# Splitting the 32-wide block inversion into two independently chained column halves, with first-trip weight-split and layer-norm work moved to other points of the Vector engine's program

A Trainium2 kernel in raw Bass, reviewed for correctness before it was run.

## The reference

~~~python
import numpy as np
import jax
import jax.numpy as jnp
def _softmax(x, axis=-1):
    return jax.nn.softmax(x, axis=axis)
def _gelu(x):
    return jax.nn.gelu(x, approximate=True)
def _silu(x):
    return jax.nn.silu(x)
def _sigmoid(x):
    return jax.nn.sigmoid(x)
def _layernorm(x, axis=-1, eps=1e-05):
    m = jnp.mean(x, axis=axis, keepdims=True)
    v = jnp.var(x, axis=axis, keepdims=True)
    return (x - m) / jnp.sqrt(v + eps)
def _scatter_add(tgt, idx, src, axis=0):
    return tgt.at[idx].add(src)
def _segment_sum(src, seg, n):
    return jax.ops.segment_sum(src, seg, n)
kernel_name = 'mk_prb_d1_jaxref_r4_9ba0bd'
def setup_inputs(seed: int=0):
    np.random.seed(seed)
    _w = jnp.asarray
    def _L0_attn_setup():
        import jax, jax.numpy as jnp
        import numpy as np
        B, T, HIDDEN = (2, 1024, 512)
        NUM_HEADS, HEAD_K, HEAD_V = (6, 64, 128)
        KEY_DIM, VALUE_DIM = (NUM_HEADS * HEAD_K, NUM_HEADS * HEAD_V)
        CONV_K, CHUNK, EPS = (4, 64, 1e-05)
        def short_conv(x, w):
            K = w.shape[1]
            xp = jnp.pad(x, ((0, 0), (K - 1, 0), (0, 0)))
            y = sum((xp[:, i:i + x.shape[1], :] * w[:, i] for i in range(K)))
            return jax.nn.silu(y)
        def l2norm(x):
            return x * jax.lax.rsqrt(jnp.sum(x * x, -1, keepdims=True))
        def _step(S, xs):
            qt, kt, vt, gt, bt = xs
            S = S * jnp.exp(gt)[..., None, None]
            pred = jnp.einsum('bhk,bhkv->bhv', kt, S)
            delta = (vt - pred) * bt[..., None]
            S = S + jnp.einsum('bhk,bhv->bhkv', kt, delta)
            return (S, jnp.einsum('bhk,bhkv->bhv', qt, S))
        def _chunk(S, xs):
            return jax.lax.scan(_step, S, xs)
        _chunk_ckpt = jax.checkpoint(_chunk)
        def gated_delta_rule(q, k, v, g, beta):
            b, t, h, dk = q.shape
            dv = v.shape[-1]
            q = l2norm(q) * dk ** (-0.5)
            k = l2norm(k)
            nc = t // CHUNK
            def to_scan(x):
                x = x.reshape(b, nc, CHUNK, *x.shape[2:])
                return jnp.moveaxis(x, 0, 2)
            xs = tuple(map(to_scan, (q, k, v, g, beta)))
            S0 = jnp.zeros((b, h, dk, dv), q.dtype)
            _, o = jax.lax.scan(_chunk_ckpt, S0, xs)
            return jnp.moveaxis(o, 2, 0).reshape(b, t, h, dv)
        key = jax.random.key(seed)
        ks = jax.random.split(key, 14)
        def lin(k, fi, fo):
            return jax.random.normal(k, (fi, fo), jnp.float32) / np.sqrt(fi)
        A = jax.random.uniform(ks[11], (NUM_HEADS,), minval=0.001, maxval=16.0)
        dt = jnp.exp(jax.random.uniform(ks[12], (NUM_HEADS,)) * (np.log(0.1) - np.log(0.001)) + np.log(0.001))
        dt = jnp.clip(dt, 0.0001)
        return {'hidden_states': jax.random.normal(ks[0], (B, T, HIDDEN), jnp.float32), 'Wq': lin(ks[1], HIDDEN, KEY_DIM), 'Wk': lin(ks[2], HIDDEN, KEY_DIM), 'Wv': lin(ks[3], HIDDEN, VALUE_DIM), 'Wa': lin(ks[4], HIDDEN, NUM_HEADS), 'Wb': lin(ks[5], HIDDEN, NUM_HEADS), 'Wg': lin(ks[6], HIDDEN, VALUE_DIM), 'Wo': lin(ks[7], VALUE_DIM, HIDDEN), 'conv_wq': jax.random.normal(ks[8], (KEY_DIM, CONV_K), jnp.float32) / np.sqrt(CONV_K), 'conv_wk': jax.random.normal(ks[9], (KEY_DIM, CONV_K), jnp.float32) / np.sqrt(CONV_K), 'conv_wv': jax.random.normal(ks[10], (VALUE_DIM, CONV_K), jnp.float32) / np.sqrt(CONV_K), 'A_log': jnp.log(A), 'dt_bias': dt + jnp.log(-jnp.expm1(-dt)), 'norm_weight': jnp.ones((HEAD_V,), jnp.float32)}
    _L0_attn_in = _L0_attn_setup()
    def _L0_ffn_setup():
        import jax, jax.numpy as jnp
        import numpy as np
        HIDDEN = 512
        INTER = 2048
        COMPRESSION = 128.9
        def _n_ctrl(out_size, in_size):
            return max(16, int(out_size * in_size / COMPRESSION))
        def _catmull_rom_grid(n_ctrl, n_samples):
            t = np.linspace(0.0, n_ctrl - 1.0, n_samples, dtype=np.float64)
            i = np.clip(np.floor(t).astype(np.int64), 0, n_ctrl - 2)
            f = (t - i).astype(np.float32)
            idx = np.stack([np.clip(i + k, 0, n_ctrl - 1) for k in (-1, 0, 1, 2)], axis=0)
            return (jnp.asarray(idx.astype(np.int32)), jnp.asarray(f))
        def spline_reconstruct(control_points, out_size, in_size):
            n = out_size * in_size
            idx, f = _catmull_rom_grid(control_points.shape[0], n)
            p0, p1, p2, p3 = (control_points[idx[0]], control_points[idx[1]], control_points[idx[2]], control_points[idx[3]])
            f2 = f * f
            f3 = f2 * f
            w = 0.5 * (2.0 * p1 + (p2 - p0) * f + (2.0 * p0 - 5.0 * p1 + 4.0 * p2 - p3) * f2 + (3.0 * p1 - p0 - 3.0 * p2 + p3) * f3)
            return w.reshape(out_size, in_size)
        key = jax.random.key(seed)
        k0, k1, k2, k3 = jax.random.split(key, 4)
        hidden_states = jax.random.normal(k0, (4, 512, HIDDEN), dtype=jnp.float32)
        gate_cp = jax.random.normal(k1, (_n_ctrl(INTER, HIDDEN),), dtype=jnp.float32) * 0.02
        up_cp = jax.random.normal(k2, (_n_ctrl(INTER, HIDDEN),), dtype=jnp.float32) * 0.02
        down_cp = jax.random.normal(k3, (_n_ctrl(HIDDEN, INTER),), dtype=jnp.float32) * 0.02
        return {'hidden_states': hidden_states, 'gate_cp': gate_cp, 'up_cp': up_cp, 'down_cp': down_cp}
    _L0_ffn_in = _L0_ffn_setup()
    _d = {'L0_attn_hidden_states': _L0_attn_in['hidden_states'], 'L0_attn_Wq': _L0_attn_in['Wq'], 'L0_attn_Wk': _L0_attn_in['Wk'], 'L0_attn_Wv': _L0_attn_in['Wv'], 'L0_attn_Wa': _L0_attn_in['Wa'], 'L0_attn_Wb': _L0_attn_in['Wb'], 'L0_attn_Wg': _L0_attn_in['Wg'], 'L0_attn_Wo': _L0_attn_in['Wo'], 'L0_attn_conv_wq': _L0_attn_in['conv_wq'], 'L0_attn_conv_wk': _L0_attn_in['conv_wk'], 'L0_attn_conv_wv': _L0_attn_in['conv_wv'], 'L0_attn_A_log': _L0_attn_in['A_log'], 'L0_attn_dt_bias': _L0_attn_in['dt_bias'], 'L0_attn_norm_weight': _L0_attn_in['norm_weight'], 'L0_ffn_gate_cp': _L0_ffn_in['gate_cp'], 'L0_ffn_up_cp': _L0_ffn_in['up_cp'], 'L0_ffn_down_cp': _L0_ffn_in['down_cp']}
    _x0 = _d['L0_attn_hidden_states']
    _d['L0_attn_hidden_states'] = jax.random.normal(jax.random.fold_in(jax.random.key(seed), 1), (1, 2048, 512), dtype=_x0.dtype)
    del _x0
    return _d
def reference(L0_attn_hidden_states, L0_attn_Wq, L0_attn_Wk, L0_attn_Wv, L0_attn_Wa, L0_attn_Wb, L0_attn_Wg, L0_attn_Wo, L0_attn_conv_wq, L0_attn_conv_wk, L0_attn_conv_wv, L0_attn_A_log, L0_attn_dt_bias, L0_attn_norm_weight, L0_ffn_gate_cp, L0_ffn_up_cp, L0_ffn_down_cp):
    def _L0_attn_ref(hidden_states, Wq, Wk, Wv, Wa, Wb, Wg, Wo, conv_wq, conv_wk, conv_wv, A_log, dt_bias, norm_weight):
        import jax, jax.numpy as jnp
        import numpy as np
        B, T, HIDDEN = (2, 1024, 512)
        NUM_HEADS, HEAD_K, HEAD_V = (6, 64, 128)
        KEY_DIM, VALUE_DIM = (NUM_HEADS * HEAD_K, NUM_HEADS * HEAD_V)
        CONV_K, CHUNK, EPS = (4, 64, 1e-05)
        def short_conv(x, w):
            K = w.shape[1]
            xp = jnp.pad(x, ((0, 0), (K - 1, 0), (0, 0)))
            y = sum((xp[:, i:i + x.shape[1], :] * w[:, i] for i in range(K)))
            return jax.nn.silu(y)
        def l2norm(x):
            return x * jax.lax.rsqrt(jnp.sum(x * x, -1, keepdims=True))
        def _step(S, xs):
            qt, kt, vt, gt, bt = xs
            S = S * jnp.exp(gt)[..., None, None]
            pred = jnp.einsum('bhk,bhkv->bhv', kt, S)
            delta = (vt - pred) * bt[..., None]
            S = S + jnp.einsum('bhk,bhv->bhkv', kt, delta)
            return (S, jnp.einsum('bhk,bhkv->bhv', qt, S))
        def _chunk(S, xs):
            return jax.lax.scan(_step, S, xs)
        _chunk_ckpt = jax.checkpoint(_chunk)
        def gated_delta_rule(q, k, v, g, beta):
            b, t, h, dk = q.shape
            dv = v.shape[-1]
            q = l2norm(q) * dk ** (-0.5)
            k = l2norm(k)
            nc = t // CHUNK
            def to_scan(x):
                x = x.reshape(b, nc, CHUNK, *x.shape[2:])
                return jnp.moveaxis(x, 0, 2)
            xs = tuple(map(to_scan, (q, k, v, g, beta)))
            S0 = jnp.zeros((b, h, dk, dv), q.dtype)
            _, o = jax.lax.scan(_chunk_ckpt, S0, xs)
            return jnp.moveaxis(o, 2, 0).reshape(b, t, h, dv)
        b, t, _ = hidden_states.shape
        q = short_conv(hidden_states @ Wq, conv_wq).reshape(b, t, NUM_HEADS, HEAD_K)
        k = short_conv(hidden_states @ Wk, conv_wk).reshape(b, t, NUM_HEADS, HEAD_K)
        v = short_conv(hidden_states @ Wv, conv_wv).reshape(b, t, NUM_HEADS, HEAD_V)
        beta = jax.nn.sigmoid(hidden_states @ Wb)
        g = -jnp.exp(A_log) * jax.nn.softplus(hidden_states @ Wa + dt_bias)
        o = gated_delta_rule(q, k, v, g, beta)
        gate = (hidden_states @ Wg).reshape(b, t, NUM_HEADS, HEAD_V)
        o = o * jax.lax.rsqrt(jnp.mean(o * o, -1, keepdims=True) + EPS) * norm_weight
        o = o * jax.nn.silu(gate)
        return o.reshape(b, t, VALUE_DIM) @ Wo
    def _L0_ffn_ref(hidden_states, gate_cp, up_cp, down_cp):
        import jax, jax.numpy as jnp
        import numpy as np
        HIDDEN = 512
        INTER = 2048
        COMPRESSION = 128.9
        def _n_ctrl(out_size, in_size):
            return max(16, int(out_size * in_size / COMPRESSION))
        def _catmull_rom_grid(n_ctrl, n_samples):
            t = np.linspace(0.0, n_ctrl - 1.0, n_samples, dtype=np.float64)
            i = np.clip(np.floor(t).astype(np.int64), 0, n_ctrl - 2)
            f = (t - i).astype(np.float32)
            idx = np.stack([np.clip(i + k, 0, n_ctrl - 1) for k in (-1, 0, 1, 2)], axis=0)
            return (jnp.asarray(idx.astype(np.int32)), jnp.asarray(f))
        def spline_reconstruct(control_points, out_size, in_size):
            n = out_size * in_size
            idx, f = _catmull_rom_grid(control_points.shape[0], n)
            p0, p1, p2, p3 = (control_points[idx[0]], control_points[idx[1]], control_points[idx[2]], control_points[idx[3]])
            f2 = f * f
            f3 = f2 * f
            w = 0.5 * (2.0 * p1 + (p2 - p0) * f + (2.0 * p0 - 5.0 * p1 + 4.0 * p2 - p3) * f2 + (3.0 * p1 - p0 - 3.0 * p2 + p3) * f3)
            return w.reshape(out_size, in_size)
        gate_w = spline_reconstruct(gate_cp, INTER, HIDDEN)
        up_w = spline_reconstruct(up_cp, INTER, HIDDEN)
        down_w = spline_reconstruct(down_cp, HIDDEN, INTER)
        gate = jnp.einsum('bsh,ih->bsi', hidden_states, gate_w)
        up = jnp.einsum('bsh,ih->bsi', hidden_states, up_w)
        inter = jax.nn.silu(gate) * up
        return jnp.einsum('bsi,hi->bsh', inter, down_w)
    x = L0_attn_hidden_states
    xn = _layernorm(x, axis=-1)
    x = x + _L0_attn_ref(xn, L0_attn_Wq, L0_attn_Wk, L0_attn_Wv, L0_attn_Wa, L0_attn_Wb, L0_attn_Wg, L0_attn_Wo, L0_attn_conv_wq, L0_attn_conv_wk, L0_attn_conv_wv, L0_attn_A_log, L0_attn_dt_bias, L0_attn_norm_weight) + _L0_ffn_ref(xn, L0_ffn_gate_cp, L0_ffn_up_cp, L0_ffn_down_cp)
    return x
_drawn_inputs = setup_inputs
def setup_inputs(seed=0):
    import zlib
    import numpy as np
    out = dict(_drawn_inputs(seed))
    spreads = {'L0_attn_norm_weight': (1.0, 0.2)}
    factors = {}
    for name, (base, spread) in spreads.items():
        noise = np.random.default_rng([zlib.crc32(name.encode()), seed]).standard_normal(out[name].shape)
        drawn = base * np.exp(spread * noise) if base else spread * noise
        out[name] = jnp.asarray(drawn.astype(out[name].dtype))
    for name, factor in factors.items():
        out[name] = (out[name] * factor).astype(out[name].dtype)
    return out
~~~

## The kernel before

This version passed the check below.

Parts that the change does not touch are left out, as marked.

~~~python
import concourse.bass as bass
from concourse import mybir
from contextlib import ExitStack
import numpy as np
F32 = mybir.dt.float32
F16 = mybir.dt.float16
BF16 = mybir.dt.bfloat16
U8 = mybir.dt.uint8
ALU = mybir.AluOpType
ACT = mybir.ActivationFunctionType
T_ALL, D = 2048, 512
HB = D // 128
ST = 512
NST = T_ALL // ST
CH = 128
NCH = ST // CH
NH, DK, DV = 6, 64, 128
NPAIR = NH // 2
KD, VD = NH * DK, NH * DV
TAPS = 4
NQK = 2 * KD // 128
NV = VD // 128
NBLK = NQK + NV
WCOLS = 2 * KD + 2 * VD
EPS = 1e-5
INTER = 2048
IB = INTER // 128
SUB = 32
NSUB = CH // SUB
NINST = NSUB * NCH * NH
W_SCALE = 64.0
NCP = max(16, int(INTER * D / 128.9))
NCOL = INTER * D // 128
NCR = NCOL // 128
HALF = NH // 2 * 128
NSTG = 4
KQ_HEADS = ((0, 2), (1, 3), (4,), (5,))
# ... lines 38 to 53 left out
class At:
# ... lines 55 to 59 left out
    def idx(self):
        return self.off if self.reg is None else self.reg + self.off
    def first(self):
        return self.reg is None and self.off == 0
class Steps:
    def __init__(self, per):
        self.per, self.n = per, 0
    def start(self, at):
        assert self.n in (0, self.per), (self.n, self.per)
        self.at, self.n = at, 0
    def next(self):
        self.n += 1
        return self.at.val(self.per, self.n)
# ... lines 73 to 109 left out
class Preparation:
# ... lines 111 to 136 left out
    def parts(self, i):
        P = self.P
# ... lines 139 to 148 left out
    def load_piece(self, eng, i):
        if i >= NSTG:
            eng.wait_ge(self.lo_done, self.count(i - NSTG))
        if i < len(self.pieces):
            w, c0, _ = self.pieces[i]
            src = w.rearrange("(b p) n -> p b n", p=128)[:, :, c0:c0 + 384]
        else:
            h0 = 3 * (i - len(self.pieces))
            src = self.A.Wo.rearrange("(h p) n -> p h n", p=128)[:, h0:h0 + 3, :]
        eng.dma_start(self.parts(i)[0], src).then_inc(self.staged[i % NSTG], 16)
    def load_decay_weights(self, sp):
        sp.dma_start(self.ab_stage[:, :, 0:NH], self.A.Wa.rearrange("(b p) n -> p b n", p=128)).then_inc(self.ab_in, 16)
# ... lines 161 to 171 left out
    SMALL = 16 * (2 + 2 * NPAIR + 3)
# ... lines 173 to 180 left out
    def gather_control_points(self, sp):
        scr, runs = self.scr, self.A.runs
        sp.wait_ge(self.padded, 12 * 16)
        for c0, c1, j0 in runs:
            src = bass.AP(tensor=scr.pad.tensor, offset=scr.pad.offset + j0,
                          ap=[[NCP + 3, 3], [1, 5], [1, c1 - c0]])
            sp.dma_start(scr.ctrl[:, :, c0:c1], src, allow_slow_non_contiguous=c1 - c0 == 1).then_inc(self.gathered, 16)
        sp.wait_ge(self.gathered, 16 * len(runs))
        for m in range(3):
# ... lines 190 to 200 left out
    def piece_high(self, act, i):
        act.wait_ge(self.staged[i % NSTG], 16 * (i // NSTG + 1))
        src, hi, _ = self.parts(i)
        if i == len(self.pieces):
# ... lines 205 to 209 left out
    def decay_rates(self, act):
        P = self.P
# ... lines 212 to 215 left out
    def decay_weights_low(self, dve):
        dve.wait_ge(self.hi_done, 3)
        self.nc.vector.scalar_tensor_tensor(out=self.P.wab_lo[:], in0=self.ab_stage[:], scalar=W_SCALE, in1=self.P.wab_hi[:],
                                            op0=ALU.mult, op1=ALU.subtract).then_inc(self.lo_done, 1)
    def piece_low(self, dve, i):
        dve.wait_ge(self.hi_done, self.count(i))
        src, hi, lo = self.parts(i)
        scale = W_SCALE if i < len(self.pieces) else self.nw_s[:]
        self.nc.vector.scalar_tensor_tensor(out=lo, in0=src, scalar=scale, in1=hi,
                                            op0=ALU.mult, op1=ALU.subtract).then_inc(self.lo_done, 1)
    def spline_coefficients(self, dve):
        nc, ctrl, co, t1, t2, dcf, dsp = self.nc, self.ctrl, self.co, self.t1, self.t2, self.dcf, self.dsp
        step = [0]
        def link(ins):
            step[0] += 1
            ins.then_inc(self.sp_step, 1)
            dve.wait_ge(self.sp_step, step[0])
        dve.wait_ge(self.small_in, self.SMALL)
        link(nc.vector.tensor_scalar(self.frac1, self.frac, -1.0, None, ALU.add))
# ... lines 235 to 265 left out
        stt(out=dsp[:, :, 1, :, :, :].rearrange(whole), in0=dcf[:].rearrange(whole), scalar=W_SCALE,
            in1=dsp[:, :, 0, :, :, :].rearrange(whole), op0=ALU.mult, op1=ALU.subtract).then_inc(self.coef_lo, 1)
    def constants(self, pool):
        P, const_made = self.P, self.const_made
        n = [0]
        def made(ins):
            n[0] += 1
            ins.then_inc(const_made, 1)
            pool.wait_ge(const_made, n[0])
        g = self.nc.gpsimd
        made(g.memset(P.ident[:], 0.0))
# ... lines 277 to 295 left out
def attend(nc, A, scr, P, nst=NST):
    uses, per = bank_uses()
    with ExitStack() as ctx:
        def sb(name, shape, dt=F32):
            return ctx.enter_context(nc.sbuf_tensor(name, shape, dt))
        def sem(name):
            return ctx.enter_context(nc.semaphore(name))
        NCHH = NCH * NH
        xb = sb("xb", [128, NCH, D])
        x_hi = sb("x_hi", [128, HB, ST], F16)
        x_lo = sb("x_lo", [128, HB, ST], F16)
        raw = sb("raw", [128, 3, ST + TAPS - 1])
        cv = sb("cv", [128, 2, ST])
        kq = sb("kq", [128, NPAIR, 2, ST])
        vT = sb("vT", [128, 3, ST])
        V = sb("V", [128, NCH, NH, DV])
        gate = sb("gate", [128, NCH, VD])
        ktok = sb("ktok", [128, NCH, KD])
        BA = sb("BA", [128, 2, NCHH, CH])
        eg = sb("eg", [128, 2, NH, CH])
        Tbd = sb("Tbd", [128, NCHH, CH])
        W = sb("W", [128, NCHH, CH])
        T1 = sb("T1", [64, 2, NH, 64])
        X2s = sb("X2s", [128, 2, NH, 64])
        og_hi = sb("og_hi", [128, NH, CH], F16)
        og_lo = sb("og_lo", [128, NH, CH], F16)
        xr = sb("xr", [128, 2, D])
        junk = sb("junk", [128, NH, DV], BF16)
        bin_ = sb("bin", [NINST, SUB * SUB])
        tin = sb("tin", [NINST, SUB * SUB])
        tmp = sb("tmp", [NINST, 256])
        mv = sb("mv", [128, NCH, 2])
        stats = sb("stats", [128, NCH, 6])
        rstd = sb("rstd", [128, NCH])
        ln_d = sb("ln_d", [128, NCH])
        ab = sb("ab", [128, NCH, 2 * NH])
        z, az, nb, e1, ln1, beta, g = (sb(n, [128, NCH, NH]) for n in ("z", "az", "nb", "e1", "ln1", "beta", "g"))
        eb = sb("eb", [128, NCH, NH])
        sums = sb("sums", [128, 4 * NCHH])
        rk2, cj, eq, nk, gam, ngam, suf, ks = (sb(n, [128, NCHH]) for n in
                                               ("rk2", "cj", "eq", "nk", "gam", "ngam", "suf", "ks"))
        gC = sb("gC", [128, NCH, NPAIR])
        ss = sb("ss", [128, 2, NH])
        t6 = sb("t6", [128, 2, NH])
        rn = sb("rn", [128, 2, NH])
        rb = BA[:, 0, :, :]
        Rr, U = rb[:, 0:NH, :], rb[:, NH:2 * NH, :]
        O = rb[:, 2 * NH:4 * NH, :].rearrange("p (r h) d -> p r h d", r=2)
        sq = BA[:, 1, :, :].rearrange("p (n a) c -> p n (a c)", n=NQK)
        E, gm = eg[:, 0], eg[:, 1]
        tap_products = (eg[:].rearrange("p a h c -> p (a h c)").rearrange("p (t n) -> p t n", t=TAPS - 1), xb[:, 0:TAPS - 1, :])
        bank = [ctx.enter_context(nc.psum_tensor(f"bank{i}", [128, 512], F32)) for i in range(8)]
# ... lines 348 to 351 left out
        ab_ready, ab_exp, ab_ln, g_ready = sem("ab_ready"), sem("ab_exp"), sem("ab_ln"), sem("g_ready")
        dve_step, t32_step = sem("dve_step"), sem("t32_step")
        halo_used, raw_ready, cv_ready, silu_done, sq_ready = (
            sem("halo_used"), sem("raw_ready"), sem("cv_ready"), sem("silu_done"), sem("sq_ready"))
# ... lines 356 to 384 left out
        def _(pe):
            def claim(u, s):
# ... lines 387 to 389 left out
                return bank[b], full[b]
            def split_product(out, w_hi, w_lo, x_hi_, x_lo_, swap, first=True, last=True):
                todo = ((w_hi, x_hi_), (w_hi, x_lo_), (w_lo, x_hi_))
                for i, (w, xx) in enumerate(todo):
# ... lines 394 to 605 left out
            pe.wait_ge(prep.lo_done, 9)
            with pe.Fori(0, nst - 1) as r:
                s, b = At(r, 1), At(r, 0)
                for c in range(NCH):
                    recur(b, c)
                    if c == 1:
                        ln_transposes(s, range(0, NCH // 2))
                    if c == 2:
                        ln_transposes(s, range(NCH // 2, NCH))
                decay_products(s)
                outputs_end(b, lambda n: block_products(s, n))
                local(s, range(2, NQK))
            b = At(None, nst - 1)
            for c in range(NCH):
                recur(b, c)
            outputs_end(b, lambda n: None)
        @block.vector
        def _(dve):
            steps = Steps(DVE_STEPS)
            t32 = Steps(T32_STEPS)
            v = nc.vector
            def ln_moments(s):
                dve.wait_ge(x_in, s.val(16, 16))
                for t in range(NCH):
                    v.bn_stats(stats[:, t, :], xb[:, t, :]).then_inc(ln_step, 1)
                dve.wait_ge(ln_step, s.val(LN_STEPS, NCH))
                def link_ln(ins, n):
                    ins.then_inc(ln_step, 1)
                    dve.wait_ge(ln_step, s.val(LN_STEPS, NCH + n))
                link_ln(v.tensor_tensor(mv[:, :, 0], stats[:, :, 1], stats[:, :, 4], ALU.add), 1)
                link_ln(v.tensor_tensor(ln_d[:], stats[:, :, 1], stats[:, :, 4], ALU.subtract), 2)
                link_ln(v.tensor_tensor(mv[:, :, 1], stats[:, :, 2], stats[:, :, 5], ALU.add), 3)
                link_ln(v.tensor_scalar(mv[:, :, 0], mv[:, :, 0], 0.5, None, ALU.mult), 4)
                link_ln(v.tensor_tensor(ln_d[:], ln_d[:], ln_d[:], ALU.mult), 5)
                link_ln(v.tensor_scalar(mv[:, :, 1], mv[:, :, 1], 1.0 / D, EPS, ALU.mult, ALU.add), 6)
                v.scalar_tensor_tensor(out=mv[:, :, 1], in0=ln_d[:], scalar=0.25, in1=mv[:, :, 1],
                                       op0=ALU.mult, op1=ALU.add).then_inc(ln_stats, 1)
            def ln_apply(s):
                dve.wait_ge(ln_rstd, s.val(1, 1))
                for t in range(NCH):
                    v.tensor_scalar(xb[:, t, :], xb[:, t, :], mv[:, t, 0:1], rstd[:, t:t + 1],
                                    ALU.subtract, ALU.mult).then_inc(xn_ready, 1)
            def xn_parts(s, tiles):
                for t in tiles:
                    ps, d = out_of(("ln", t))
                    dve.wait_ge(xhi_ready, s.val(NCH, t + 1))
                    cols = slice(CH * t, CH * t + CH)
                    v.tensor_tensor(x_lo[:, :, cols], ps[:].rearrange("p (b c) -> p b c", b=HB), x_hi[:, :, cols],
                                    ALU.subtract).then_inc(d, 1)
            def link(ins):
                n = steps.next()
                ins.then_inc(dve_step, 1)
                dve.wait_ge(dve_step, n)
            def decays(s):
# ... lines 660 to 663 left out
                link(v.scalar_tensor_tensor(out=z[:], in0=ab[:, :, 0:NH], scalar=1.0 / W_SCALE,
                                            in1=P.dtb[:].unsqueeze(1).broadcast_to([128, NCH, NH]), op0=ALU.mult, op1=ALU.add))
                link(v.tensor_scalar(nb[:], ab[:, :, NH:2 * NH], -1.0 / W_SCALE, None, ALU.mult))
                v.scalar_tensor_tensor(out=az[:], in0=z[:], scalar=-1.0, in1=z[:], op0=ALU.mult, op1=ALU.max).then_inc(ab_ready, 1)
            def decays_end(s):
# ... lines 669 to 672 left out
                link(v.scalar_tensor_tensor(out=z[:], in0=z[:], scalar=0.0, in1=ln1[:], op0=ALU.max, op1=ALU.add))
                v.tensor_tensor(g[:], z[:], P.nega[:].unsqueeze(1).broadcast_to([128, NCH, NH]), ALU.mult).then_inc(g_ready, 1)
            def convolve(s, blocks):
                for i in range(TAPS):
# ... lines 677 to 711 left out
            def k_tokens(s, c):
                filled(dve, ("ktr", c), s)
                ps, d = out_of(("ktr", c))
                v.tensor_tensor(ktok[:, c, :].rearrange("p (h k) -> p h k", h=NH), ps[:, 0:KD].rearrange("p (h k) -> p h k", h=NH),
                                ks[:, NH * c:NH * c + NH].unsqueeze(2).broadcast_to([128, NH, DK]), ALU.mult).then_inc(d, 1)
            def scores(s, c):
                for hf in range(2):
                    ready(dve, ("D", c, hf), s)
                for p, heads in enumerate(KQ_HEADS):
                    u = ("KQ", c, p)
                    filled(dve, u, s)
                    ps, d = out_of(u)
                    for k, h in enumerate(heads):
                        ins = v.scalar_tensor_tensor(out=BA[:, :, ch(c, h), :],
                                                     in0=ps[:, 256 * k:256 * k + 256].rearrange("p (k c) -> p k c", k=2),
                                                     scalar=cj[:, ch(c, h):ch(c, h) + 1],
                                                     in1=E[:, h, :].unsqueeze(1).broadcast_to([128, 2, CH]),
                                                     op0=ALU.mult, op1=ALU.mult)
                    ins.then_inc(d, 1)
            def invert_blocks(s):
                t32.start(s)
                def chain(ins):
                    n = t32.next()
                    ins.then_inc(t32_step, 1)
                    dve.wait_ge(t32_step, n)
                if not s.first():
                    dve.wait_ge(t_out, s.val(16, 0))
                    dve.wait_ge(tt_out, s.val(16, 0))
                chain(v.memset(tin[:], 0.0))
                chain(v.memset(tin[:, 0:SUB * SUB:SUB + 1], 1.0))
                dve.wait_ge(b_in, s.val(16, 16))
                tv = tin[:].rearrange("p (i c) -> p i c", i=SUB)
                for j in range(SUB - 1):
                    n, m = SUB - 1 - j, j + 1
                    prod = tmp[:, 0:n * m].rearrange("p (i c) -> p i c", i=n)
                    chain(v.tensor_tensor(prod, bin_[:, SUB * j + j + 1:SUB * j + SUB].unsqueeze(2).broadcast_to([NINST, n, m]),
                                          tv[:, j, 0:m].unsqueeze(1).broadcast_to([NINST, n, m]), ALU.mult))
                    chain(v.tensor_tensor(tv[:, j + 1:SUB, 0:m], tv[:, j + 1:SUB, 0:m], prod, ALU.subtract))
                chain(v.tensor_copy(bin_[:].rearrange("p (c i) -> p c i", c=SUB), tin[:].rearrange("p (i c) -> p c i", i=SUB)))
            def heads3(ps):
                return ps[:, 0:HALF].rearrange("p (h d) -> p h d", h=3)
            def heads64(ps, lo_):
                return ps[lo_:lo_ + 64, 0:64 * NH].rearrange("p (h d) -> p h d", h=NH)
            def solve(s):
                dve.wait_ge(v_conv, s.val(NV, NV - 1))
                for k in range(NCH + 3):
                    if k < NCH:
                        for hf in range(2):
                            filled(dve, ("X", k, hf), s)
                            ps, d = out_of(("X", k, hf))
                            v.tensor_tensor(eg[:, k % 2, hf:NH:2, :], heads3(ps),
                                            P.level32[:].unsqueeze(1).broadcast_to([128, 3, CH]), ALU.mult).then_inc(d, 1)
                    c = k - 1
                    if 0 <= c < NCH:
                        filled(dve, ("Y", c), s)
                        ps, d = out_of(("Y", c))
                        v.tensor_tensor(T1[:, c % 2, :, :], Tbd[0:64, NH * c:NH * c + NH, 0:64], heads64(ps, 0),
                                        ALU.subtract).then_inc(d, 1)
                        for hf in range(2):
                            filled(dve, ("Z", c, hf), s)
                            ps, d = out_of(("Z", c, hf))
                            ws = W[:, NH * c + hf:NH * c + NH:2, :]
                            v.tensor_tensor(ws, ws, heads3(ps), ALU.subtract).then_inc(d, 1)
                    c = k - 3
                    if 0 <= c < NCH:
# ... lines 777 to 780 left out
                        w = W[0:64, NH * c:NH * c + NH, 64:128]
                        v.tensor_tensor(w, w, heads64(ps, 0), ALU.subtract).then_inc(d, 1)
            def right_sides(s, c):
                for hf in range(2):
# ... lines 785 to 817 left out
                                                 in1=gate[:, c, DV * h:DV * h + DV], op0=ALU.mult, op1=ALU.mult)
                ins.then_inc(og_ready, 1)
            def og_part(s, c):
                for hf in range(2):
                    dve.wait_ge(oghi_ready, s.val(2 * NCH, 2 * c + hf + 1))
                    ps, d = out_of(("OT", c, hf))
                    hs = slice(hf, NH, 2)
                    v.tensor_tensor(og_lo[:, hs, :], heads3(ps), og_hi[:, hs, :], ALU.subtract).then_inc(d, 1)
            def residual(s, c):
                u = ("WO", c)
                filled(dve, u, s)
                ps, d = out_of(u)
                dve.wait_ge(xr_in[c % 2], s.val(16 * NCH // 2, 16 * (c // 2 + 1)))
                v.scalar_tensor_tensor(out=xr[:, c % 2, :], in0=ps[:], scalar=W_SCALE ** -2, in1=xr[:, c % 2, :],
                                       op0=ALU.mult, op1=ALU.add).then_inc(d, 1)
            def local(s, first):
                for n in range(first, NQK, 2):
                    convolve(s, (n, n + 1))
                token_scales(s)
                for c in range(NCH):
                    scores(s, c)
                    if c < NCH // 2:
                        k_tokens(s, 2 * c)
                        k_tokens(s, 2 * c + 1)
                query_scales(s)
                if s.first():
                    prep.spline_coefficients(dve)
                invert_blocks(s)
                solve(s)
            def recur(b, c, following=None):
                right_sides(b, c)
                if following is not None:
                    ln_moments(following)
                if c >= 1:
                    mean_squares(b, c - 1)
                if c >= 2:
                    residual(b, c - 2)
                if c >= 1:
                    gated(b, c - 1)
                state(b, c)
                if following is not None:
                    ln_apply(following)
                if c >= 1:
                    og_part(b, c - 1)
                outputs(b, c)
            def outputs_end(b):
                mean_squares(b, NCH - 1)
                gated(b, NCH - 1)
                residual(b, NCH - 2)
                og_part(b, NCH - 1)
            s0 = At(None, 0)
            steps.start(s0)
            ln_moments(s0)
            ln_apply(s0)
            for i in range(2):
                prep.piece_low(dve, i)
            prep.decay_weights_low(dve)
            xn_parts(s0, range(NCH))
            prep.piece_low(dve, 2)
            prep.piece_low(dve, 3)
            dve.wait_ge(prep.small_in, prep.SMALL)
            decays(s0)
            dve.wait_ge(prep.nega_ready, 2)
            dve.wait_ge(prep.const_made, CONSTANTS)
            convolve(s0, (0, 1))
            decays_end(s0)
            convolve(s0, (2, 3))
            convolve(s0, (4, 5))
            for i in range(NSTG, 2 * NSTG):
                prep.piece_low(dve, i)
            local(s0, NQK)
            with dve.Fori(0, nst - 1) as r:
                s, b = At(r, 1), At(r, 0)
                steps.start(s)
                recur(b, 0, s)
                recur(b, 1)
                xn_parts(s, range(0, NCH // 2))
                recur(b, 2)
                xn_parts(s, range(NCH // 2, NCH))
                recur(b, 3)
                decays(s)
                outputs_end(b)
                convolve(s, (0, 1))
                residual(b, NCH - 1)
                decays_end(s)
                local(s, 2)
            b = At(None, nst - 1)
            for c in range(NCH):
                recur(b, c)
            outputs_end(b)
            residual(b, NCH - 1)
        @block.scalar
        def _(act):
            sc = nc.scalar
            def xn_high(s, tiles):
                if not s.first() and tiles[0] == 0:
                    act.wait_ge(spilled, s.val(32, 0))
                for t in tiles:
# ... lines 916 to 919 left out
            def decays(s):
# ... lines 921 to 923 left out
                act.wait_ge(ab_exp, s.val(2, 1))
                sc.activation(ln1[:], e1[:], ACT.Ln, bias=P.ones[:, 0:1]).then_inc(ab_ln, 1)
            def gates(s, c, h):
                if not s.first():
# ... lines 928 to 1091 left out
        @block.gpsimd
        def _(pool):
            g_ = nc.gpsimd
            def ln_scale(s):
                pool.wait_ge(ln_stats, s.val(1, 1))
                g_.tensor_tensor(out=rstd[:], in0=mv[:, :, 1], in1=P.mhalf[:, 0:NCH], op=ALU.pow).then_inc(ln_rstd, 1)
            def spill(s):
                for t in (NCH - 2, NCH - 1):
                    ready(pool, ("ln", t), s)
                pool.dma_start(scr.xh[s.idx()], x_hi[:].rearrange("p b c -> p (b c)")).then_inc(spilled, 16)
                pool.dma_start(scr.xl[s.idx()], x_lo[:].rearrange("p b c -> p (b c)")).then_inc(spilled, 16)
            def norm_scale(s, c):
                pool.wait_ge(t6_ready, s.val(NCH, c + 1))
                g_.tensor_tensor(out=rn[:, c % 2, :], in0=t6[:, c % 2, :], in1=P.mhalf[:, 0:NH], op=ALU.pow).then_inc(rn_ready, 1)
            def halo(s, n):
                ready(pool, ("blk", n), s)
                g_.tensor_tensor(out=raw[:, n % 3, 0:TAPS - 1], in0=P.halo[:, n, :], in1=P.zeros[:], op=ALU.add).then_inc(halo_used, 1)
                pool.wait_ge(halo_used, s.val(NBLK, n + 1))
                g_.tensor_tensor(out=P.halo[:, n, :], in0=raw[:, n % 3, ST:ST + TAPS - 1], in1=P.zeros[:], op=ALU.add).then_inc(raw_ready, 1)
            def add_taps(s, n):
                i = n - NQK
                tp, c = tap_products[i % 2], cv[:, n % 2, :]
                pool.wait_ge(taps_ready, s.val(NV, i + 1))
                g_.tensor_tensor(out=c, in0=c, in1=tp[:, 0, :], op=ALU.add).then_inc(tap_step, 1)
                g_.tensor_tensor(out=tp[:, 1, :], in0=tp[:, 1, :], in1=tp[:, 2, :], op=ALU.add).then_inc(tap_step, 1)
                pool.wait_ge(tap_step, s.val(2 * NV, 2 * i + 2))
                g_.tensor_tensor(out=c, in0=c, in1=tp[:, 1, :], op=ALU.add).then_inc(v_conv, 1)
            def square(s, n):
                pool.wait_ge(silu_done, s.val(NBLK, n + 1))
                src = kq[:, n % NPAIR, n // NPAIR, :]
                g_.tensor_tensor(out=square_of(n), in0=src, in1=src, op=ALU.mult).then_inc(sq_ready, 1)
            def masked_g(s, c):
                if c:
                    filled(pool, ("D", c - 1, 1), s)
                g_.tensor_tensor(out=gm[:], in0=P.upto[:].unsqueeze(1).broadcast_to([128, NH, CH]),
                                 in1=g[:, c, :].unsqueeze(2).broadcast_to([128, NH, CH]), op=ALU.mult).then_inc(gm_ready, 1)
            def mask_weights(s, c):
                ready(pool, ("KQ", c, len(KQ_HEADS) - 1), s)
# ... lines 1130 to 1132 left out
            def local(s):
                for n in range(NQK):
                    halo(s, n)
                    if n == 4:
                        pool.wait_ge(g_ready, s.val(1, 1))
                        masked_g(s, 0)
                    if n >= 2:
# ... lines 1140 to 1160 left out
            local(s0)
            pool.wait_ge(prep.coef_out, 12 * 16)
            g_.memset(Tbd[:], 0.0)
            g_.memset(W[:], 0.0).then_inc(prep.cleared, 1)
# ... lines 1165 to 1178 left out
        def _(sp):
# ... lines 1180 to 1195 left out
            def exchange(s):
# ... lines 1197 to 1200 left out
                sp.wait_ge(b_out, s.val(16 * NSUB, 16 * NSUB))
                sp.dma_start(bin_[:], scr.b.rearrange("q c j i -> (q c) (j i)")).then_inc(b_in, 16)
                if s.first():
                    prep.store_coefficients(sp)
                sp.wait_ge(t32_step, s.val(T32_STEPS, T32_STEPS - 1))
                sp.dma_start(scr.t.rearrange("q c i k -> (q c) (i k)"), tin[:]).then_inc(t_out, 16)
                sp.wait_ge(t32_step, s.val(T32_STEPS, T32_STEPS))
                sp.dma_start(scr.tt.rearrange("q c k i -> (q c) (k i)"), bin_[:]).then_inc(tt_out, 16)
                sp.wait_ge(t_out, s.val(16, 16))
                if s.first():
                    sp.wait_ge(prep.cleared, 1)
                for q in range(NSUB):
                    rows = slice(SUB * q, SUB * q + SUB)
                    sp.dma_start(Tbd[rows, :, rows], scr.t[q].rearrange("c i k -> i c k")).then_inc(tbd_in, 16)
                sp.wait_ge(tt_out, s.val(16, 16))
                for q in range(NSUB):
                    rows = slice(SUB * q, SUB * q + SUB)
                    sp.dma_start(W[rows, :, rows], scr.tt[q].rearrange("c k i -> k c i")).then_inc(w_in, 16)
            s0 = At(None, 0)
# ... lines 1220 to 1222 left out
            prep.pad_control_points(sp)
            for i in range(NSTG, 2 * NSTG):
                prep.load_piece(sp, i)
            prep.gather_control_points(sp)
            load_residual(s0, 0)
            load_residual(s0, 1)
            exchange(s0)
            with sp.Fori(0, nst - 1) as r:
                s, b = At(r, 1), At(r, 0)
                load_x(s, b)
                store_all(b)
                exchange(s)
                load_residual(s, 0)
                load_residual(s, 1)
            store_all(At(None, nst - 1))
            for i in range(2):
                sp.wait_ge(y_out[i], 16 * NCH // 2 * nst)
            sp.wait_ge(spilled, 32 * nst)
CONSTANTS = 16
DVE_STEPS = 3 * NQK + 5 + 2
LN_STEPS = NCH + 6
T32_STEPS = 3 + 2 * (SUB - 1)
def feed(nc, A, scr, nst=NST):
    with ExitStack() as ctx:
        def sb(name, shape, dt=F32):
            return ctx.enter_context(nc.sbuf_tensor(name, shape, dt))
        def sem(name):
            return ctx.enter_context(nc.semaphore(name))
        NM = 3
        GC = NCOL // IB
        gu_hi = sb("gu_hi", [128, 2, HB, INTER], F16)
        gu_lo = sb("gu_lo", [128, 2, HB, INTER], F16)
        d_hi = sb("d_hi", [128, IB, D], F16)
        d_lo = sb("d_lo", [128, IB, D], F16)
        x_hi = sb("fx_hi", [128, HB, ST], F16)
        x_lo = sb("fx_lo", [128, HB, ST], F16)
        it_hi = sb("it_hi", [128, IB, ST], F16)
        it_lo = sb("it_lo", [128, IB, ST], F16)
        sg = sb("sg", [128, 2, ST])
        hh = sb("hh", [128, 2, ST])
        yr = sb("yr", [128, 2, D])
        wt = sb("wt", [128, 2, GC])
        knot = sb("knot", [128, 2, GC])
# ... lines 1266 to 1270 left out
        pg = [ctx.enter_context(nc.psum_tensor(f"pg{i}", [128, 512], F32)) for i in range(2)]
        pu = [ctx.enter_context(nc.psum_tensor(f"pu{i}", [128, 512], F32)) for i in range(2)]
        pw = [ctx.enter_context(nc.psum_tensor(f"pw{i}", [128, 512], F32)) for i in range(4)]
        const_in, x_in, y_in, y_out = sem("const_in"), sem("fx_in"), [sem(f"y_in{i}") for i in range(2)], [sem(f"out{i}") for i in range(2)]
        coef_in = [sem(f"coef_in{i}") for i in range(2)]
        poly_made, first_copied, picked, w_hi_made, w_made = (
# ... lines 1277 to 1289 left out
        def by_block(t, m):
            nb = HB if m < 2 else IB
            return t.rearrange("p (o b) -> p b o", b=nb)
        @block.sync
        def _(sp):
# ... lines 1295 to 1305 left out
                    sp.wait_ge(down_read, s.val(NCH, t + 1))
                    sp.dma_start(o_v[s.val(NCH, t)], yr[:, t % 2, :]).then_inc(y_out[t % 2], 16)
            s0 = At(None, 0)
            for i in range(IB):
                load_coef(i)
            store(s0)
            with sp.Fori(0, nst - 1) as r:
                store(At(r, 1))
            for i in range(2):
                sp.wait_ge(y_out[i], 16 * NCH // 2 * nst)
        @block.gpsimd
        def _(pool):
            def load_x(s):
                if not s.first():
                    pool.wait_ge(up_made, s.val(IB, 0))
                pool.dma_start(x_hi[:].rearrange("p b c -> p (b c)"), scr.xh[s.idx()]).then_inc(x_in, 16)
                pool.dma_start(x_lo[:].rearrange("p b c -> p (b c)"), scr.xl[s.idx()]).then_inc(x_in, 16)
            def load_y(s, t):
                if not (s.first() and t < 2):
                    pool.wait_ge(y_out[t % 2], s.val(16 * NCH // 2, 16 * (t // 2)))
                pool.dma_start(yr[:, t % 2, :], y_v[s.idx(), t]).then_inc(y_in[t % 2], 16)
            load_x(At(None, 0))
            for t in range(NCH):
                load_y(At(None, 0), t)
            with pool.Fori(0, nst - 1) as r:
                load_x(At(r, 1))
                for t in range(NCH):
                    load_y(At(r, 1), t)
        @block.tensor
        def _(pe):
            def polynomial(q):
                i, m = q // NM, q % NM
                if m == 0:
                    pe.wait_ge(coef_in[i % 2], 64 * (i // 2 + 1))
                if q >= 2:
                    pe.wait_ge(picked, q - 1)
                for a in range(2):
                    ins = nc.tensor.matmul(pw[2 * (q % 2) + a][:], powers[:], coef[:, i % 2, 2 * m + a, :], start=True, stop=True)
                ins.then_inc(poly_made, 1)
            def gate_up(s, i, m):
                ps, made, read = ((pg[i % 2], gate_made, sg_ready), (pu[i % 2], up_made, h_ready))[m]
                if not (s.first() and i < 2):
                    pe.wait_ge(read, s.val(IB, i - 1))
                for hb in range(HB):
# ... lines 1350 to 1354 left out
            def down(s, t):
                if not (s.first() and t < 2):
                    pe.wait_ge(down_read, s.val(NCH, t - 1))
                ps, tok = pw[t % 2], slice(CH * t, CH * t + CH)
                for i in range(IB):
                    if t == 0 and i in (0, IB - 2, IB - 1):
                        pe.wait_ge(it_ready, s.val(IB, max(i + 1, IB - 2)))
                    nc.tensor.matmul(ps[:], it_hi[:, i, tok], d_hi[:, i, :], start=i == 0, stop=False)
# ... lines 1363 to 1389 left out
        def _(act):
            sc = nc.scalar
            act.dma_start(pow_in[:], A.powers).then_inc(const_in, 16)
            act.dma_start(rows[:], A.rows).then_inc(const_in, 16)
            def first_cubic(q):
                act.wait_ge(poly_made, q + 1)
# ... lines 1396 to 1430 left out
        def _(dve):
# ... lines 1432 to 1442 left out
            def weight_lo(q):
                dve.wait_ge(w_hi_made, q + 1)
                i, m = q // NM, q % NM
                v.tensor_tensor(weight_block(1, m, i), by_block(wt[:, q % 2, :], m), weight_block(0, m, i), ALU.subtract).then_inc(w_made, 1)
            def product(s, i):
                dve.wait_ge(sg_ready, s.val(IB, i + 1))
# ... lines 1449 to 1452 left out
            def inter_lo(s, i):
                dve.wait_ge(hi_ready, s.val(IB, i + 1))
                v.tensor_tensor(it_lo[:, i, :], hh[:, i % 2, :], it_hi[:, i, :], ALU.subtract).then_inc(it_ready, 1)
            def finish(s, t):
                dve.wait_ge(down_made, s.val(NCH, t + 1))
# ... lines 1458 to 1460 left out
            s0 = At(None, 0)
            dve.wait_ge(const_in, 32)
            v.tensor_copy(powers[:], pow_in[:]).then_inc(powers_ready, 1)
            def make(q):
# ... lines 1465 to 1514 left out
def build(nc, A, nst=NST):
    def dram(name, shape, dt=F32):
        return nc.dram_tensor(name, shape, dt, kind="Internal").ap()
    scr = Scratch(dram)
    with ExitStack() as ctx:
        def sb(name, shape, dt=F32):
            return ctx.enter_context(nc.sbuf_tensor(name, shape, dt))
        P = Persistent(sb)
        attend(nc, A, scr, P, nst)
    feed(nc, A, scr, nst)
_INS = dict(x="L0_attn_hidden_states", Wq="L0_attn_Wq", Wk="L0_attn_Wk", Wv="L0_attn_Wv", Wa="L0_attn_Wa",
# ... lines 1526 to 1528 left out
def kernel(**inputs):
# ... lines 1530 to 1534 left out
    aps = {n: nc.dram_tensor(f"in_{n}", a.shape, mybir.dt.from_np(a.dtype), kind="ExternalInput").ap()
           for n, a in arrays.items()}
    out = nc.dram_tensor("out", [1, T_ALL, D], F32, kind="ExternalOutput").ap()
# ... lines 1538 to 1541 left out
~~~

## The change

The forward substitution that inverts the 32×32 diagonal blocks was one strict chain on the Vector engine, with a semaphore wait after every instruction. The new version splits the columns of `tin` into two halves, gives each its own part of `tmp` and its own `done_to` count, and so lets one half's instruction run behind the other's. The change also spreads the last three `piece_low` calls between the first trip's `scores`, and splits the layer-norm statistics into `ln_tile_stats` and `ln_moments` so that each wait falls after other useful work. The feed-forward kernel's Pool loads now wait for its constants.

~~~diff
--- before.py
+++ after.py
@@ -322,9 +322,9 @@
         xr = sb("xr", [128, 2, D])
         junk = sb("junk", [128, NH, DV], BF16)
         bin_ = sb("bin", [NINST, SUB * SUB])
         tin = sb("tin", [NINST, SUB * SUB])
-        tmp = sb("tmp", [NINST, 256])
+        tmp = sb("tmp", [NINST, 5 * SUB * SUB // 16])
         mv = sb("mv", [128, NCH, 2])
         stats = sb("stats", [128, NCH, 6])
         rstd = sb("rstd", [128, NCH])
         ln_d = sb("ln_d", [128, NCH])
@@ -623,12 +623,13 @@
         def _(dve):
             steps = Steps(DVE_STEPS)
             t32 = Steps(T32_STEPS)
             v = nc.vector
-            def ln_moments(s):
+            def ln_tile_stats(s):
                 dve.wait_ge(x_in, s.val(16, 16))
                 for t in range(NCH):
                     v.bn_stats(stats[:, t, :], xb[:, t, :]).then_inc(ln_step, 1)
+            def ln_moments(s):
                 dve.wait_ge(ln_step, s.val(LN_STEPS, NCH))
                 def link_ln(ins, n):
                     ins.then_inc(ln_step, 1)
                     dve.wait_ge(ln_step, s.val(LN_STEPS, NCH + n))
@@ -729,26 +730,40 @@
                                                      op0=ALU.mult, op1=ALU.mult)
                     ins.then_inc(d, 1)
             def invert_blocks(s):
                 t32.start(s)
-                def chain(ins):
-                    n = t32.next()
+                def step(ins):
                     ins.then_inc(t32_step, 1)
-                    dve.wait_ge(t32_step, n)
+                    return t32.next()
                 if not s.first():
                     dve.wait_ge(t_out, s.val(16, 0))
                     dve.wait_ge(tt_out, s.val(16, 0))
-                chain(v.memset(tin[:], 0.0))
-                chain(v.memset(tin[:, 0:SUB * SUB:SUB + 1], 1.0))
+                dve.wait_ge(t32_step, step(v.memset(tin[:], 0.0)))
+                ones = step(v.memset(tin[:, 0:SUB * SUB:SUB + 1], 1.0))
                 dve.wait_ge(b_in, s.val(16, 16))
                 tv = tin[:].rearrange("p (i c) -> p i c", i=SUB)
+                half = SUB // 2
+                done_to = [ones, ones]
                 for j in range(SUB - 1):
-                    n, m = SUB - 1 - j, j + 1
-                    prod = tmp[:, 0:n * m].rearrange("p (i c) -> p i c", i=n)
-                    chain(v.tensor_tensor(prod, bin_[:, SUB * j + j + 1:SUB * j + SUB].unsqueeze(2).broadcast_to([NINST, n, m]),
-                                          tv[:, j, 0:m].unsqueeze(1).broadcast_to([NINST, n, m]), ALU.mult))
-                    chain(v.tensor_tensor(tv[:, j + 1:SUB, 0:m], tv[:, j + 1:SUB, 0:m], prod, ALU.subtract))
-                chain(v.tensor_copy(bin_[:].rearrange("p (c i) -> p c i", c=SUB), tin[:].rearrange("p (i c) -> p c i", i=SUB)))
+                    n = SUB - 1 - j
+                    todo = []
+                    for k in range(2):
+                        c0, c1 = half * k, min(half * (k + 1), j + 1)
+                        if c0 < c1:
+                            prod = tmp[:, half * half * k:half * half * k + n * (c1 - c0)]
+                            todo.append((k, c0, c1, prod.rearrange("p (i c) -> p i c", i=n)))
+                    for k, c0, c1, prod in todo:
+                        dve.wait_ge(t32_step, done_to[k])
+                        done_to[k] = step(v.tensor_tensor(
+                            prod, bin_[:, SUB * j + j + 1:SUB * j + SUB].unsqueeze(2).broadcast_to([NINST, n, c1 - c0]),
+                            tv[:, j, c0:c1].unsqueeze(1).broadcast_to([NINST, n, c1 - c0]), ALU.mult))
+                    for k, c0, c1, prod in todo:
+                        dve.wait_ge(t32_step, done_to[k])
+                        rest = tv[:, j + 1:SUB, c0:c1]
+                        done_to[k] = step(v.tensor_tensor(rest, rest, prod, ALU.subtract))
+                dve.wait_ge(t32_step, done_to[0])
+                dve.wait_ge(t32_step, done_to[1])
+                step(v.tensor_copy(bin_[:].rearrange("p (c i) -> p c i", c=SUB), tv))
             def heads3(ps):
                 return ps[:, 0:HALF].rearrange("p (h d) -> p h d", h=3)
             def heads64(ps, lo_):
                 return ps[lo_:lo_ + 64, 0:64 * NH].rearrange("p (h d) -> p h d", h=NH)
@@ -835,8 +850,10 @@
                     convolve(s, (n, n + 1))
                 token_scales(s)
                 for c in range(NCH):
                     scores(s, c)
+                    if s.first() and c < NSTG - 1:
+                        prep.piece_low(dve, NSTG + 1 + c)
                     if c < NCH // 2:
                         k_tokens(s, 2 * c)
                         k_tokens(s, 2 * c + 1)
                 query_scales(s)
@@ -846,28 +863,31 @@
                 solve(s)
             def recur(b, c, following=None):
                 right_sides(b, c)
                 if following is not None:
-                    ln_moments(following)
+                    ln_tile_stats(following)
                 if c >= 1:
                     mean_squares(b, c - 1)
                 if c >= 2:
                     residual(b, c - 2)
                 if c >= 1:
                     gated(b, c - 1)
                 state(b, c)
                 if following is not None:
-                    ln_apply(following)
+                    ln_moments(following)
                 if c >= 1:
                     og_part(b, c - 1)
                 outputs(b, c)
+                if following is not None:
+                    ln_apply(following)
             def outputs_end(b):
                 mean_squares(b, NCH - 1)
                 gated(b, NCH - 1)
                 residual(b, NCH - 2)
                 og_part(b, NCH - 1)
             s0 = At(None, 0)
             steps.start(s0)
+            ln_tile_stats(s0)
             ln_moments(s0)
             ln_apply(s0)
             for i in range(2):
                 prep.piece_low(dve, i)
@@ -882,10 +902,9 @@
             convolve(s0, (0, 1))
             decays_end(s0)
             convolve(s0, (2, 3))
             convolve(s0, (4, 5))
-            for i in range(NSTG, 2 * NSTG):
-                prep.piece_low(dve, i)
+            prep.piece_low(dve, NSTG)
             local(s0, NQK)
             with dve.Fori(0, nst - 1) as r:
                 s, b = At(r, 1), At(r, 0)
                 steps.start(s)
@@ -1240,9 +1259,9 @@
             sp.wait_ge(spilled, 32 * nst)
 CONSTANTS = 16
 DVE_STEPS = 3 * NQK + 5 + 2
 LN_STEPS = NCH + 6
-T32_STEPS = 3 + 2 * (SUB - 1)
+T32_STEPS = 3 + 2 * (SUB - 1) + SUB - 2
 def feed(nc, A, scr, nst=NST):
     with ExitStack() as ctx:
         def sb(name, shape, dt=F32):
             return ctx.enter_context(nc.sbuf_tensor(name, shape, dt))
@@ -1323,8 +1342,9 @@
             def load_y(s, t):
                 if not (s.first() and t < 2):
                     pool.wait_ge(y_out[t % 2], s.val(16 * NCH // 2, 16 * (t // 2)))
                 pool.dma_start(yr[:, t % 2, :], y_v[s.idx(), t]).then_inc(y_in[t % 2], 16)
+            pool.wait_ge(const_in, 32)
             load_x(At(None, 0))
             for t in range(NCH):
                 load_y(At(None, 0), t)
             with pool.Fori(0, nst - 1) as r:
~~~

## The check

The check is the build for the chip, then a run in the instruction-level simulator with its race detector on. The run must end, and the outputs must be finite and agree with the reference within bounds. The ways it can end:

A. it passes
B. a data race: two accesses to the same memory (SBUF, PSUM or DRAM) that nothing orders, a PSUM bank conflict among them
C. a semaphore race: a wait that different increments can meet, or an increment or clear that is not ordered with a wait and can change what the wait sees
D. deadlock or hang: instructions wait on each other for ever, whether the build finds the cycle, the simulator stops, or the run times out
E. NaN or inf turns up in an output or on the way
F. wrong values: finite, but they differ from the reference by more than the check allows
G. a read of memory that was never written or still holds another tile's data, or an access out of bounds
H. the build refuses the kernel: no space, an operand or instruction that the hardware rules do not allow, or a check of the builder such as low-precision accumulation
I. the chip stops the program with an error

## The review, before the run

**Step counts.** `invert_blocks` issues two memsets. For j = 0..15 only half 0 has columns, which gives 16·2 = 32 steps. For j = 16..30 both halves run, which gives 15·4 = 60. With the final copy the total is 95, and `3 + 2 * (SUB - 1) + SUB - 2` = 95. The sync engine's wait for `T32_STEPS - 1` = 94 therefore covers every write of `tin`. Its wait for 95 covers `bin_`. `t32.start` asserts the same number.

**`tmp`.** Half 0 needs at most 16·16 = 256 floats, at j = 15. Half 1 needs (31−j)(j−15), at most 8·8 = 64, at j = 23. The new size is 5·1024/16 = 320, so the halves are disjoint and fit. The extra 256 bytes per partition are the only space cost. The visible tiles are large, so a little doubt stays about space.

**Ordering of the halves.** Each multiply waits for its own half's last subtract, and each subtract waits for its own multiply. Half 0 writes only columns 0..15 and half 1 only 16 and up, and the multiplies read row j of their own columns. Half 1 starts at j = 16 from the identity value, since no half-0 write touches column 16. A wait on `done_to[k]` counts in-order increments of one engine, as `xn_ready` already does. Interleaved in-place writes without a wait between them already occur in `solve` on `W`. Both halves are awaited before the final copy.

**Layer norm.** `ln_step` still gets 4 + 6 increments per trip in the same order. `ln_apply` now follows `outputs(b, 0)`. It still precedes the transposes that PE issues after `recur(b, 1)`, and nothing visible in trip b needs `xn_ready` earlier. This looks safe.

**Feed Pool wait.** `const_in` gets 2·16 from the scalar engine's first two DMAs, so `pool.wait_ge(const_in, 32)` is met.

**Moved `piece_low`.** Pieces 5, 6 and 7 now follow `scores(s, 0..2)`. `lo_done` still reaches 9, in the same order. The staging buffers and PE's first-trip order are not shown. A staging alias with `BA` could give a race, and a PE wait for piece 5 ahead of the first KQ product would give a hang. Some risk stays here.

**Final copy, the least trusted place.** The old line read `tin[:].rearrange("p (i c) -> p c i", i=SUB)` into `bin_` viewed as `p c i`, which is a transpose: `bin_[32c+i] = tin[32i+c]`. The new line is `step(v.tensor_copy(bin_[:].rearrange("p (c i) -> p c i", c=SUB), tv))`. But `tv` is `"p (i c) -> p i c"`, the untransposed view.

Both operands have shape [96, 32, 32], so nothing rejects the copy. Element [a, b] now goes from `tin[32a+b]` to `bin_[32a+b]`, a plain copy. T[1,0] sits in `tin[32]` and should land in `bin_[1]`. That slot now receives `tin[1]` = T[0,1] = 0, and T[1,0] lands in `bin_[32]`.

The consumers are unchanged. The store writes `scr.tt.rearrange("q c k i -> (q c) (k i)")`, and the load fills `W[rows, :, rows]` from `"c k i -> k c i"`, so `W` must hold Tᵀ beside `Tbd` = T. `solve` confirms this by updating the upper-right block, `W[0:64, ..., 64:128]`. All four 32×32 diagonal blocks of every `W` are now lower instead of upper triangular, for every chunk and head, in all four trips.

The off-diagonal entries are products of beta, decay and key overlaps, so they are not small. The error reaches the solved deltas, the state and the attention output, and `Wo` adds it to x. The values are the same finite numbers in wrong places, and the output is rms-normalised. A non-finite result would need the state to grow very fast over 16 chunks.

A: 3%, B: 5%, C: 1%, D: 4%, E: 3%, F: 81%, G: 1%, H: 2%, I: 0%

Forecast: F

## The result

The version gave wrong values.

~~~text
output 0 (1, 2048, 512): relative error 2.164e-01 (under 2e-2 is asked for); farthest at (0, 893, 61): 0.6423576474189758 for -1.1909942626953125
~~~

## The repair

A later version passed the same check. Against the failing version:

~~~diff
--- before.py
+++ after.py
@@ -756,19 +756,19 @@
                         done_to[k] = step(v.tensor_tensor(
                             prod, bin_[:, SUB * j + j + 1:SUB * j + SUB].unsqueeze(2).broadcast_to([NINST, n, c1 - c0]),
                             tv[:, j, c0:c1].unsqueeze(1).broadcast_to([NINST, n, c1 - c0]), ALU.mult))
                     for k, c0, c1, prod in todo:
                         dve.wait_ge(t32_step, done_to[k])
                         rest = tv[:, j + 1:SUB, c0:c1]
                         done_to[k] = step(v.tensor_tensor(rest, rest, prod, ALU.subtract))
                 dve.wait_ge(t32_step, done_to[0])
                 dve.wait_ge(t32_step, done_to[1])
-                step(v.tensor_copy(bin_[:].rearrange("p (c i) -> p c i", c=SUB), tv))
+                step(v.tensor_copy(bin_[:].rearrange("p (c i) -> p c i", c=SUB), tin[:].rearrange("p (i c) -> p c i", i=SUB)))
             def heads3(ps):
                 return ps[:, 0:HALF].rearrange("p (h d) -> p h d", h=3)
             def heads64(ps, lo_):
                 return ps[lo_:lo_ + 64, 0:64 * NH].rearrange("p (h d) -> p h d", h=NH)
             def solve(s):
                 dve.wait_ge(v_conv, s.val(NV, NV - 1))
                 for k in range(NCH + 3):
                     if k < NCH:
                         for hf in range(2):
~~~

## Why

**The fault.** It is the last line of `invert_blocks`: `step(v.tensor_copy(bin_[:].rearrange("p (c i) -> p c i", c=SUB), tv))`. The loop leaves the block inverse T in `tin`, row-major: T[i, c] is at `tin[32*i + c]`. The final copy exists to put the transpose of T into `bin_`.

The version before read its source as `tin[:].rearrange("p (i c) -> p c i", i=SUB)`, which swaps the two axes. The changed line reads `tv`, defined as `tin[:].rearrange("p (i c) -> p i c", i=SUB)`, which does not swap them. Element [a, b] of the copy therefore goes from `tin[32a + b]` to `bin_[32a + b]`, and `bin_` becomes a plain copy of `tin`.

For example, `bin_[1]` should receive T[1, 0] from `tin[32]`. It receives `tin[1]`, which is T[0, 1] = 0. T[1, 0] lands in `bin_[32]` instead. The diagonal is right either way.

**How it reaches the output.** The sync engine waits for all `T32_STEPS` and then stores `bin_` as `scr.tt`, under the reading `"q c k i -> (q c) (k i)"`. It loads that into `W[rows, :, rows]` through `"c k i -> k c i"`. `Tbd` is filled from `scr.t`, which holds T itself.

Before the change the diagonal blocks of `W` were Tᵀ. Now they are T, with the strictly triangular entries on the wrong side. This holds for all 96 blocks (`NINST`) of each trip.

`solve` and the later work that reads `W` then run on wrong diagonal blocks, and the attention output is added to x. All entries stay finite, so the check reports a relative error of 2.164e-01 against the 2e-2 allowed.

Nothing objects earlier. Both operands have shape [96, 32, 32], the byte ranges are the same as before, and every wait still holds. On these square blocks the lost transpose passed every part of the check except the comparison.

**The repair.** It changes one line, putting `tin[:].rearrange("p (i c) -> p c i", i=SUB)` back as the source. That restores the transpose in `bin_`, so it cures the fault.

The rest of the change is still in the version that passed: the two column halves with `done_to`, the larger `tmp`, the new `T32_STEPS`, the moved `piece_low` calls, the split of `ln_moments`, the moved `ln_apply` call, and the `const_in` wait on the feed's Pool engine. None of them causes the failure.

**Not settled.** The tool gives one error figure and one farthest element, (0, 893, 61). Token 893 lies in the second 512-token tile, in the seventh chunk of 128. The tool does not say which element is wrong first, nor how the error divides among the users of `W`, some of which are in lines left out.

## On a chip

The fault would do the same harm on a chip: the copy is a legal instruction that moves the right number of elements to the wrong places, and no ordering or timing is involved. This rests on the kernel's code; no chip run is shown.

## The review in hindsight

The review named the fault and the letter. The deciding step was to compare the old source view with the new one instead of taking `tv` as a shorter name for it: "But `tv` is `"p (i c) -> p i c"`, the untransposed view." It then carried one element, T[1, 0], through both versions.

It also checked what the consumers expect. It read the `scr.tt` store, the load into `W` and the block that `solve` updates before concluding that the transpose was needed.

The parts it closed by counting, such as the 95 steps and the 320 floats of `tmp`, stayed in the passing version unchanged. Its leftover doubt about the moved `piece_low` calls concerned lines left out above, and the passing run showed no fault there.

## What to carry to other kernels

When a rewrite replaces a `rearrange` expression with an existing view, compare the output axis order of the two patterns and follow one off-diagonal element through each. On square blocks a lost transpose keeps shape, element count, byte ranges and semaphore counts, so the build, the waits and the race detector have nothing to object to, and in a run it is left to the comparison with the reference to show it. Give that check to the small edits at the edge of a large restructuring too: here the restructured loop is unchanged in the version that passed, and the tidied final copy was the fault.
